# A change to a kernel

A Trainium2 kernel in raw Bass. Each change is traced through the code before it is run; then its result is given, and at the end why.

## The inputs

From the reference program:

~~~python
kernel_name = 'mk_seq_preln_d2_jaxref_r8_2a11ef'
~~~

The reference program's inputs, by name, type and shape:

~~~text
L0_attn_x: float32 [1, 1024, 256]
L0_attn_Wq: float32 [256, 256]
L0_attn_bq: float32 [256]
L0_attn_Wk: float32 [256, 256]
L0_attn_bk: float32 [256]
L0_attn_Wv: float32 [256, 256]
L0_attn_bv: float32 [256]
L0_attn_Wo: float32 [256, 256]
L0_attn_bo: float32 [256]
L0_ffn_wq_gate: int32 [704, 256]
L0_ffn_s_gate: float32 [704]
L0_ffn_wq_up: int32 [704, 256]
L0_ffn_s_up: float32 [704]
L0_ffn_wq_down: int32 [256, 704]
L0_ffn_s_down: float32 [256]
L1_attn_Wq: float32 [256, 256]
L1_attn_Wk: float32 [256, 256]
L1_attn_Wv: float32 [256, 256]
L1_attn_Wo: float32 [256, 256]
L1_ffn_gate_w: float32 [256, 768]
L1_ffn_up_w: float32 [256, 768]
L1_ffn_down_w: float32 [768, 256]
L1_ffn_gate_scale: float32 [768]
L1_ffn_up_scale: float32 [768]
L1_ffn_down_scale: float32 [256]
~~~

## The kernel

This version passes the check below. Parts that the changes do not touch are left out, as marked.

~~~python
from contextlib import ExitStack
import numpy as np
import concourse.bass as bass
from concourse import mybir
P = 128
T, C = 1024, 256
NH, HD = 16, 16
HID0, HID1 = 704, 768
NT = T // P
CH = 512
NC = T // CH
CJ = C // P
G = 4
NG = NH // G
TPC = CH // P
LAYERS = 2
HT = 6
NEG = -3.0e38
EPS = 1e-5
ZERO_POINT = 128.0
SCALE = float(HD) ** -0.5
F32, BF16, FP16, I32 = mybir.dt.float32, mybir.dt.bfloat16, mybir.dt.float16, mybir.dt.int32
ALU = mybir.AluOpType
ACT = mybir.ActivationFunctionType
AX_X = mybir.AxisListType.X
Q_PARTS = (0, 0, 0, 1, 1, 2)
K_PARTS = (2, 0, 1, 0, 1, 0)
QK_ROWS = len(Q_PARTS) * HD
ALIBI_ROWS = (3, 0)
MAX_ROWS = 2
K_MAX = [QK_ROWS + a for a in ALIBI_ROWS]
K_EXP = [k + MAX_ROWS for k in K_MAX]
def qk_job(n):
    return n // 2 % CJ, n // (2 * CJ), n % 2
N_QK = CJ * NC * 2
def hid_rows(layer, ht):
    return min(P, (HID0, HID1)[layer] - ht * P)
def ring_a_jobs():
    jobs = []
    for L in range(LAYERS):
# ... lines 41 to 52 left out
    for L in range(LAYERS):
# ... lines 54 to 66 left out
A_AT = {job: n for n, job in enumerate(ring_a_jobs())}
B_AT = {job: n for n, job in enumerate(ring_b_jobs())}
def max_items(c):
    items = []
    if c > 0:
        items += [(qt, 0, (h,), 0, CH * c) for qt in range(TPC) for h in range(G)]
    for qt in reversed(range(TPC)):
        keys = P * (qt + 1)
        per = CH // keys
        items += [(qt, 1, tuple(range(h, h + per)), CH * c, keys) for h in range(0, G, per)]
    return items
CGS = [(0, 0), (1, 0), (2, 0), (0, 1), (1, 1), (2, 1), (3, 1), (3, 0)]
N_CG = len(CGS)
M_BANKS = 3
T_LAG = 2
TURN_AHEAD = 5
FIRST_HALF_AFTER = 5
QK_FIRST = 2
V_FIRST = (5, 2)
FIRST_TURN_AHEAD = 7
W1_AFTER = 4
FIRST_MAX_BEFORE = 6
PV_LAG = 1
W8_DOWN_AT = 3
def attention_order():
    entries = []
    waiting = []
    for cg in range(N_CG):
        for n, it in enumerate(max_items(CGS[cg][1])):
            entries.append(("max", cg, it))
            if waiting and n == T_LAG:
                entries.append(("turn", waiting.pop()))
        waiting.append(cg)
    entries.append(("turn", waiting.pop()))
    order, done = [], 0
    def upto(n):
        nonlocal done
        while done < min(n, len(entries)):
            order.append(entries[done])
            done += 1
    turned = {e[1]: n + 1 for n, e in enumerate(entries) if e[0] == "turn"}
    def wide(s):
        cg, kt = exp_steps()[s]
        return (CH - max(kt * P - CGS[cg][1] * CH, 0)) / CH
# ... lines 111 to 115 left out
    def pace(w):
        here = max(y for x, y in needed if x <= w)
        for x0, y0 in needed:
            for x1, y1 in needed:
                if x0 <= w < x1:
                    here = max(here, y0 + (y1 - y0) * (w - x0) / (x1 - x0))
        return int(here)
    at = 0.0
    for s in range(len(exp_steps())):
        upto(pace(at))
        order.append(("exp", s, 0))
# ... lines 127 to 131 left out
        at += wide(s)
    upto(len(entries))
    for s in range(len(exp_steps()) - PV_LAG, len(exp_steps())):
        order.append(("pv", s))
    return order
def exp_steps():
    return [(cg, kt) for cg in range(N_CG) for kt in range(TPC * (CGS[cg][1] + 1))]
STEPS = exp_steps()
ORDER = attention_order()
N_MAX = sum(e[0] in ("max", "turn") for e in ORDER)
LAST_STEP = {cg: max(s for s, x in enumerate(STEPS) if x[0] == cg) for cg in range(N_CG)}
def step_span(s):
    cg, kt = STEPS[s]
    g, c = CGS[cg]
    return g, c, kt, max(kt * P - c * CH, 0), kt * P >= c * CH
STEEP = [h for h in range(NH) if (P - 1) * 2.0 ** (-0.5 * (h + 1)) > 80.0]
TRI = [s for s in range(len(STEPS)) if step_span(s)[4]]
TRI_AT = {s: n for n, s in enumerate(TRI)}
N_TRI = len(TRI)
def alibi_tail():
# ... lines 152 to 157 left out
    for _ in range(3):
        part = rest.astype(bf16)
        rows.append(part)
        rest = rest - part.astype(np.float32)
    rows += [np.ones((NH, T), bf16)] * (MAX_ROWS + ALIBI_ROWS[0])
    return np.stack(rows)
def two_layer_kernel(nc, a, out, tail):
    with ExitStack() as ctx:
        def sb(name, shape, dt):
            return ctx.enter_context(nc.sbuf_tensor(name, shape, dt))
        def sem(name):
            return ctx.enter_context(nc.semaphore(name))
        ps = ctx.enter_context(nc.psum_tensor("ps", [P, 8, CH], F32))
# ... lines 171 to 176 left out
        qS = sb("qS", [P, NC, NH, CH], BF16)
        kS = sb("kS", [P, NH, T], BF16)
        v1 = sb("v1", [P, NT, NH, 2 * HD], F32)
        prob = sb("prob", [P, 3, G, CH], F32)
        oT = sb("oT", [P, NG, T], F32)
        onT = sb("onT", [P, 2, CJ, P], F32)
        rec = sb("rec", [P, 2, NH], F32)
        mx = sb("mx", [P, 2, TPC, G, 2], F32)
        mm = sb("mm", [P, 2, TPC * G], F32)
        mneg = sb("mneg", [P, 2, 2, G, TPC], BF16)
# ... lines 187 to 190 left out
        w1T = sb("w1T", [P, 4, CJ, C], F32)
        bqk = sb("bqk", [P, 2, CJ], F32)
        bv = sb("bv", [P, CJ], F32)
        bo = sb("bo", [P, C], F32)
        flat = prob[:, :, :, :].rearrange("p r g q -> p (r g q)")
        after_lead = 2 * HT * C + CJ * HID0
        slot_words = 3 * CH // 2
        in_xn = xn[:, :, :].rearrange("p t i -> p (t i)")
        def half_words(words):
            return words.bitcast(BF16).rearrange("p (r q) -> p r q", r=3)
        part_slots = [parts[:, n] for n in range(4)]
        part_slots += [half_words(flat[:, after_lead + n * slot_words:after_lead + (n + 1) * slot_words]) for n in range(2)]
        part_slots += [half_words(in_xn[:, n * slot_words:(n + 1) * slot_words]) for n in range(2)]
        g0 = flat[:, 0:2 * HT * C].rearrange("p (m k i) -> p m k i", m=2, k=HT)
        d0 = flat[:, 2 * HT * C:2 * HT * C + CJ * HID0].rearrange("p (j i) -> p j i", j=CJ)
        s0 = sb("s0", [P, 2, HT], F32)
        sd0 = sb("sd0", [P, CJ], F32)
        gu0T = sb("gu0T", [P, 2, CJ, HID0], F32)
        d0T = sb("d0T", [P, HT, C], F32)
        w8 = oT[:, :, :].rearrange("p g t -> p (g t)")[:, 0:CJ * HID1]
        w8m = oT[:, :, :].rearrange("p g t -> p (g t)")[:, CJ * HID1:2 * CJ * HID1]
        w8_down = [parts[:, 2 * n:2 * n + 2].rearrange("p n r q -> p (n r q)").bitcast(F32) for n in range(2)]
        gu1 = sb("gu1", [P, 2, CJ, HID1], FP16)
        w0p = gu1[:, :, :, :].rearrange("p m j i -> p (m j i)").bitcast(F32)[:, 0:2 * CJ * C].rearrange(
            "p (m j i) -> p m j i", m=2, j=CJ)
        d1 = w0[:, :, :, :].rearrange("p m j i -> p (m j i)").bitcast(BF16)[:, 0:HT * C].rearrange("p (k i) -> p k i", k=HT)
        s1 = sb("s1", [P, 2, HT], F32)
        sd1 = sb("sd1", [P, C], F32)
        stats = sb("stats", [P, NT, 6], F32)
        mv = sb("mv", [P, NT, 2], F32)
        ve = sb("ve", [P, NT], F32)
        rstd = sb("rstd", [P, NT], F32)
        nhalf = sb("nhalf", [P, NT], F32)
        warm = sb("warm", [P, 1], F32)
        ident = sb("ident", [P, P], F32)
        identb = sb("identb", [P, P], BF16)
        mask_q = sb("mask_q", [P, P], BF16)
        junk = sb('junk', [P, 4], BF16)
        wide_mask = sb('wide_mask', [P, CH], BF16)
        mask_k = sb("mask_k", [P, P], BF16)
        q_flat = qS[:, :, :, :].rearrange("p c h t -> p (c h t)")
        fT = q_flat.bitcast(F32)[:, 0:HT * T].rearrange("p (k t) -> p k t", k=HT)
        f3 = [q_flat[:, n * HT * T:(n + 1) * HT * T].rearrange("p (k t) -> p k t", k=HT) for n in range(2)] + [kS[:, 0:HT]]
        f_whole, f_rest = prob[:, :, 0], prob[:, :, 1]
        y = prob[:, :, 2, 0:C]
        sg = rest
        x_in = [sem(f"x_in{h}") for h in range(2)]
        w0_in, wvo_in = sem("w0_in"), sem("wvo_in")
        w0_turned = sem("w0_turned")
        b0_in, bvo_in = sem("b0_in"), sem("bvo_in")
        w1_in = sem("w1_in")
        ffn0_in = sem("ffn0_in")
        ffn1s_in = sem("ffn1s_in")
        w8_in = sem("w8_in")
        tail_in = sem("tail_in")
        a_full, a_free = sem("a_full"), sem("a_free")
        b_full, b_free = sem("b_full"), sem("b_free")
        s_full, s_free = sem("s_full"), sem("s_free")
        m_full, m_free = sem("m_full"), sem("m_free")
        tri_done = sem("tri_done")
        pv_done, o_taken = sem("pv_done"), sem("o_taken")
        consts, consts_step = sem("consts"), sem("consts_step")
        stats_done, rstd_done, xn_done = sem("stats_done"), sem("rstd_done"), sem("xn_done")
        rstd_step = sem("rstd_step")
        dve_step = sem("dve_step")
        hi_done, mid_done, lo_done = sem("hi_done"), sem("mid_done"), sem("lo_done")
        stacked = [sem(f"stacked{n}") for n in range(N_QK)]
        mneg_done, mT_done = sem("mneg_done"), sem("mT_done")
        m_stacked = [sem(f"m_stacked{k}") for k in range(2)]
        ones_k = sem("ones_k")
        ffn0_w = sem("ffn0_w")
        w8_exp, w8_round = sem("w8_exp"), sem("w8_round")
        bo_done = sem("bo_done")
        x_biased = sem("x_biased")
        f_done = sem("f_done")
# ... lines 266 to 269 left out
        stored = sem("stored")
        ctx.enter_context(nc.allow_non_contiguous_dma(reason="biases and scales, a few elements per partition"))
        block = ctx.enter_context(nc.Block())
        N_STEP = len(STEPS)
        def attn_w(L, m):
            if L == 0:
                return w0p[:, m] if m < 2 else w0[:, m]
            return w1T[:, m]
        def by_dim(row):
            return row.rearrange("p (m h d) -> p m d h", m=CJ, d=HD)
        def dim_first(row):
            return row.rearrange("p (m d h) -> p m d h", m=CJ, d=HD)
        @block.sync
        def _(sp):
            xin = a["L0_attn_x"].rearrange("o (t p) c -> p (o t) c", p=P)
            for h in range(2):
                sp.dma_start(x[:, 4 * h:4 * h + 4, :], xin[:, 4 * h:4 * h + 4, :]).then_inc(x_in[h], 16)
            sp.dma_start(kS[QK_ROWS:K_EXP[0], :, :], tail[0:ALIBI_ROWS[0] + MAX_ROWS]).then_inc(tail_in, 16)
            sp.dma_start(q_flat[QK_ROWS:K_MAX[0]], tail[ALIBI_ROWS[0] + MAX_ROWS:].rearrange("r h t -> r (h t)")).then_inc(tail_in, 16)
            full = HID0 // P
            for m, n in enumerate(("gate", "up")):
# ... lines 291 to 302 left out
            def spread(L, k):
                mt, c, w = qk_job(k)
                heads = slice(mt * NH // CJ, (mt + 1) * NH // CJ)
                for part, done in enumerate((hi_done, mid_done, lo_done)):
                    sp.wait_ge(done, L * N_QK + k + 1)
                    for r, stands in enumerate((Q_PARTS, K_PARTS)[w]):
                        if stands == part:
                            rows = slice(r, QK_ROWS, len(Q_PARTS))
                            dst = qS[rows, c, heads, :] if w == 0 else kS[rows, heads, c * CH:(c + 1) * CH]
                            sp.dma_start(dst, part_slots[k][:, part]).then_inc(stacked[k], 16)
            def spread_max(L, cg):
                g, c = CGS[cg]
                sp.wait_ge(mT_done, L * N_CG + cg + 1)
                sp.dma_start(qS[K_MAX[L]:K_EXP[L], c, g * G:(g + 1) * G, :], mT[:, cg % 2, :]).then_inc(m_stacked[cg % 2], 16)
            for L in range(LAYERS):
                for k in range(N_QK):
                    if (L, k) == (0, W1_AFTER):
                        for m, n in enumerate(("Wq", "Wk", "Wv", "Wo")):
                            sp.dma_start(w1r[:, m], a[f"L1_attn_{n}"].rearrange("(j p) i -> p j i", p=P)).then_inc(w1_in, 16)
                    if k == FIRST_MAX_BEFORE:
                        spread_max(L, 0)
                    spread(L, k)
                for cg in range(1, N_CG):
                    spread_max(L, cg)
                if L == 0:
                    sp.wait_ge(pv_done, N_STEP)
                    sp.dma_start(kS[K_MAX[1]:K_EXP[1], :, :], tail[ALIBI_ROWS[0]:ALIBI_ROWS[0] + MAX_ROWS]).then_inc(ones_k, 16)
            yout = out.rearrange("o (t p) c -> p (o t) c", p=P)
            for t in range(NT):
                sp.wait_ge(x_final, t + 1)
                sp.dma_start(yout[:, t, :], x[:, t, :]).then_inc(stored, 16)
            sp.wait_ge(stored, 16 * NT)
        @block.gpsimd
        def _(pool):
            k = [0]
            def chain(ins):
                ins.then_inc(consts_step, 1)
                k[0] += 1
                pool.wait_ge(consts_step, k[0])
            nc.gpsimd.memset(v1[:, :, :, HD:2 * HD], 1.0)
            nc.gpsimd.memset(nhalf[:], -0.5)
            nc.gpsimd.memset(ident[:], 0.0)
            nc.gpsimd.memset(identb[:], 0.0)
            nc.gpsimd.memset(mask_q[:], 0.0)
            nc.gpsimd.memset(wide_mask[:], 0.0)
            chain(nc.gpsimd.memset(mask_k[:], 0.0))
            for m in (ident, identb):
                nc.gpsimd.affine_select(out=m[:], in_=m[:], compare_op=ALU.not_equal, fill=1.0, base=0,
                                        pattern=[[-1, P]], channel_multiplier=1)
            nc.gpsimd.affine_select(out=mask_q[:], in_=mask_q[:], compare_op=ALU.is_ge, fill=NEG, base=0,
                                    pattern=[[-1, P]], channel_multiplier=1)
            nc.gpsimd.affine_select(out=mask_k[:], in_=mask_k[:], compare_op=ALU.is_ge, fill=NEG, base=0,
                                    pattern=[[1, P]], channel_multiplier=-1).then_inc(consts, 1)
            def round_columns(w, top, dst, cols):
                chain(nc.gpsimd.tensor_scalar(top[:, cols], top[:, cols], 2.0 ** -6, 1.5 * 2.0 ** 20, ALU.max, ALU.mult))
                chain(nc.gpsimd.tensor_tensor(w[:, cols], w[:, cols], top[:, cols], ALU.add))
                chain(nc.gpsimd.tensor_tensor(w[:, cols], w[:, cols], top[:, cols], ALU.subtract))
                chain(nc.gpsimd.tensor_scalar(top[:, cols], w[:, cols], 0.55 * 2.0 ** 120, 0.0, ALU.mult, ALU.mult))
                return nc.gpsimd.tensor_tensor(dst[:, cols], w[:, cols], top[:, cols], ALU.add)
            def round_down(quarter):
                if quarter == 0:
                    pool.wait_ge(w8_exp, 3)
                wide = HT * C // NG
                ins = round_columns(w8_down[0], w8_down[1], d1[:, :, :].rearrange("p k i -> p (k i)"),
                                    slice(quarter * wide, (quarter + 1) * wide))
                if quarter == NG - 1:
                    ins.then_inc(w8_round, 1)
            def cut_triangles(L):
                for s in TRI:
                    g, c, kt, off, _ = step_span(s)
                    if L == 1 and c == NC - 1 and off == 0:
                        round_down(g)
                    n = L * N_STEP + s
                    for pair in range(G // 2):
                        pool.wait_ge(s_free, 2 * n + pair + 1)
                        square = prob[:, n % 3, 2 * pair:2 * pair + 2, off:off + P]
                        nc.gpsimd.affine_select(out=square, in_=square, compare_op=ALU.is_ge, fill=0.0, base=0,
                                                pattern=[[0, 2], [1, P]], channel_multiplier=-1).then_inc(tri_done, 1)
            def rstd_of(n):
                half = slice(4 * (n % 2), 4 * (n % 2) + 4)
                pool.wait_ge(stats_done, n + 1)
                nc.gpsimd.tensor_scalar(ve[:, half], mv[:, half, 1], EPS, None, ALU.add).then_inc(rstd_step, 1)
                pool.wait_ge(rstd_step, n + 1)
                nc.gpsimd.tensor_tensor(rstd[:, half], ve[:, half], nhalf[:, half], ALU.pow).then_inc(rstd_done, 1)
            rstd_of(0)
            rstd_of(1)
            pool.wait_ge(rstd_done, 2)
            pool.wait_ge(ffn0_in, 16 * 10)
            for m in range(2):
                for ht in range(HT):
                    r = hid_rows(0, ht)
                    w = g0[0:r, m, ht]
                    if m * HT + ht and (r < P or ht == 0):
                        pool.wait_ge(ffn0_w, m * HT + ht)
                    nc.gpsimd.tensor_scalar(w, w.bitcast(I32), -ZERO_POINT, s0[0:r, m, ht:ht + 1], ALU.add, ALU.mult).then_inc(ffn0_w, 1)
            pool.wait_ge(ffn0_w, 2 * HT)
            for j in range(CJ):
                nc.gpsimd.tensor_scalar(d0[:, j], d0[:, j].bitcast(I32), -ZERO_POINT, sd0[:, j:j + 1], ALU.add, ALU.mult).then_inc(ffn0_w, 1)
            for m, n in enumerate(("gate", "up")):
                pool.dma_start(s1[:, m], a[f"L1_ffn_{n}_scale"].rearrange("(k p) -> p k", p=P)).then_inc(ffn1s_in, 16)
# ... lines 403 to 405 left out
            for t in range(NT):
                nc.gpsimd.tensor_tensor(x[:, t], x[:, t], bo[:], ALU.add).then_inc(x_biased, 1)
            cut_triangles(0)
            rstd_of(2)
# ... lines 410 to 424 left out
            for n in range(4):
                pool.wait_ge(stacked[n], 16 * len(Q_PARTS) * 2)
            pool.dma_start(w8_down[0].rearrange("p (j i) -> p j i", j=HT), w8_src[2]).then_inc(w8_in, 16)
            cut_triangles(1)
            rstd_of(6)
            rstd_of(7)
            for n in range(NC * HT):
                span = slice(n // HT * CH, (n // HT + 1) * CH)
                pool.wait_ge(f_left, n + 1)
                pool.wait_ge(f_mid, n + 1)
                nc.gpsimd.tensor_tensor(f3[2][:, n % HT, span], f_rest[:, n % 3], f3[1][:, n % HT, span], ALU.subtract).then_inc(f_lo, 1)
        @block.tensor
        def _(pe):
            def take_a(job):
                n = A_AT[job]
                if n >= 4:
                    pe.wait_ge(a_free, n - 3)
                return ps[:, n % 4]
            def take_b(job):
                n = B_AT[job]
                if n >= 4:
                    pe.wait_ge(b_free, n - 3)
                return ps[:, 4 + n % 4]
            def projection_v(L, t):
                bank = take_a(("v", L, t))
                for j in range(CJ):
                    mmi = nc.tensor.matmul(bank[:, 0:C], xnT[:, j, t * P:(t + 1) * P], attn_w(L, 2)[:, j, :],
                                           start=j == 0, stop=j == CJ - 1)
                mmi.then_inc(a_full, 1)
            def ln_transposes(job, ln, half, L, take, full):
                for t in range(TPC * half, TPC * (half + 1)):
                    bank = take((job, L, t))
                    pe.wait_ge(xn_done, ln * NT + t + 1)
                    for j in range(CJ):
                        mmi = nc.tensor.transpose(bank[:, j * P:(j + 1) * P], xn[:, t, j * P:(j + 1) * P], ident[:])
                    mmi.then_inc(full, 1)
            def turn_w1(m):
                bank = take_a(("w1T", m))
                if m == 0:
                    pe.wait_ge(w1_in, 16 * 4)
                for jo in range(CJ):
                    for ji in range(CJ):
                        mmi = nc.tensor.transpose(bank[:, ji * C + jo * P:ji * C + (jo + 1) * P],
                                                  w1r[:, m, jo, ji * P:(ji + 1) * P], ident[:])
                mmi.then_inc(a_full, 1)
            def turn_gate_up(m, k):
                bank = take_a((("gateT", "upT")[m], k))
                pe.wait_ge(ffn0_w, m * HT + 2 * k + 2)
                for i in range(2):
                    r = hid_rows(0, 2 * k + i)
                    for j in range(CJ):
                        mmi = nc.tensor.transpose(bank[:, j * C + i * P:j * C + i * P + r],
                                                  g0[0:r, m, 2 * k + i, j * P:(j + 1) * P], ident[0:r, 0:r])
                mmi.then_inc(a_full, 1)
            def turn_down(k):
                bank = take_a(("downT", k))
                pe.wait_ge(ffn0_w, 2 * HT + CJ)
                for i in range(2):
                    r = hid_rows(0, 2 * k + i)
                    for j in range(CJ):
                        mmi = nc.tensor.transpose(bank[0:r, i * C + j * P:i * C + (j + 1) * P],
                                                  d0[:, j, (2 * k + i) * P:(2 * k + i) * P + r], ident[:])
                mmi.then_inc(a_full, 1)
            def side_job(L, n):
                if n < NT:
                    projection_v(L, n)
                elif L == 0 and n < NT + HT:
                    turn_gate_up((n - NT) // (HT // 2), (n - NT) % (HT // 2))
                elif L == 0 and n < NT + HT + HT // 2:
                    turn_down(n - NT - HT)
                elif L == 0 and n < NT + HT + HT // 2 + 4:
                    turn_w1(n - NT - HT - HT // 2)
            def max_scores(L, n, cg, item):
                g, c = CGS[cg]
                qt, part, heads, key0, keys = item
                bank = ps[:, 4 + n % M_BANKS]
                for i, h in enumerate(heads):
                    span = bank[:, i * keys:(i + 1) * keys]
                    mmi = nc.tensor.matmul(span, qS[0:K_MAX[L], c, g * G + h, qt * P:(qt + 1) * P],
                                           kS[0:K_MAX[L], g * G + h, key0:key0 + keys], start=True, stop=part == 0)
                    if part == 1:
                        mmi = nc.tensor.matmul(span[:, keys - P:keys], identb[:], mask_q[:], start=False, stop=True)
                mmi.then_inc(m_full, 1)
            def exp_scores(L, s, pair):
                g, c, kt, off, diagonal = step_span(s)
                n = 2 * (L * N_STEP + s) + pair
                if n >= 2:
                    pe.wait_ge(s_free, n - 1)
                for i in range(2):
                    h = g * G + 2 * pair + i
                    bank = ps[:, 2 * (n % 2) + i]
                    masked = diagonal and L == 0 and h in STEEP
                    mmi = nc.tensor.matmul(bank[:, off:CH], kS[0:K_EXP[L], h, kt * P:(kt + 1) * P],
                                           qS[0:K_EXP[L], c, h, off:CH], start=True, stop=not masked)
                    if masked:
                        mmi = nc.tensor.matmul(bank[:, off:off + P], identb[:], mask_k[:], start=False, stop=True)
                mmi.then_inc(s_full, 1)
            def times_v(L, s):
                g, c, kt, off, diagonal = step_span(s)
                cg = STEPS[s][0]
                n = L * N_STEP + s
                if diagonal:
                    pe.wait_ge(tri_done, 2 * (L * N_TRI + TRI_AT[s] + 1))
                else:
                    pe.wait_ge(s_free, 2 * (n + 1))
                if kt == 0 and L * N_CG + cg >= 1:
                    pe.wait_ge(o_taken, L * N_CG + cg)
                bank = ps[:, 7]
                for h in range(G):
                    mmi = nc.tensor.matmul(bank[32 * h:32 * h + 32, off:CH], v1[:, kt, g * G + h, :],
                                           prob[:, n % 3, h, off:CH], start=kt == 0, stop=s == LAST_STEP[cg])
                mmi.then_inc(pv_done, 1)
            def attention(L):
                m_n = L * N_MAX
                pe.wait_ge(b_free, B_AT["on", L, 0])
                side = V_FIRST[L]
                ready = set()
                for n_entry, entry in enumerate(ORDER):
                    if entry[0] == "max":
                        _, cg, item = entry
                        g, c = CGS[cg]
                        for n in range(N_QK):
                            mt, nc_, _w = qk_job(n)
                            if mt == g * CJ // NG and nc_ <= c and n not in ready:
                                pe.wait_ge(stacked[n], 16 * len(Q_PARTS) * (L + 1))
                                ready.add(n)
                        if m_n - L * N_MAX >= M_BANKS or L:
                            pe.wait_ge(m_free, m_n - M_BANKS + 1)
                        max_scores(L, m_n, cg, item)
                        m_n += 1
                        if ("exp", 0, 0) in ORDER[n_entry:]:
                            side_job(L, side)
                            side += 1
                    elif entry[0] == "turn":
                        cg = entry[1]
                        pe.wait_ge(m_free, m_n - M_BANKS + 1)
                        pe.wait_ge(mneg_done, L * N_CG + cg + 1)
                        nc.tensor.transpose(ps[0:2 * G * TPC, 4 + m_n % M_BANKS, 0:P // 2].bitcast(BF16),
                                            mneg[:, cg % 2].rearrange("p s h t -> p (s h t)"), identb[:]).then_inc(m_full, 1)
                        m_n += 1
                    elif entry[0] == "exp":
                        cg, kt = STEPS[entry[1]]
                        if entry[1:] == (0, 0):
                            pe.wait_ge(a_free, A_AT["onT", L, 0])
                        if kt == 0 and entry[2] == 0:
                            pe.wait_ge(m_stacked[cg % 2], 16 * (L * N_CG // 2 + cg // 2 + 1))
                        exp_scores(L, entry[1], entry[2])
                    else:
                        times_v(L, entry[1])
            def out_projection(L):
                pe.wait_ge(m_free, (L + 1) * N_MAX)
                pe.wait_ge(o_taken, (L + 1) * N_CG)
                pe.wait_ge(s_free, 2 * (L + 1) * N_STEP)
                for t in range(NT + 2):
                    if t < NT:
                        bank = take_b(("on", L, t))
                        for g in range(NG):
                            mmi = nc.tensor.transpose(bank[:, g * P:(g + 1) * P], oT[:, g, t * P:(t + 1) * P], ident[:])
                        mmi.then_inc(b_full, 1)
                    if 1 <= t <= NT:
                        bank = take_a(("onT", L, t - 1))
                        pe.wait_ge(b_free, B_AT["on", L, t - 1] + 1)
                        for j in range(CJ):
                            mmi = nc.tensor.transpose(bank[:, j * P:(j + 1) * P], xn[:, t - 1, j * P:(j + 1) * P], ident[:])
                        mmi.then_inc(a_full, 1)
                    if t >= 2:
                        bank = take_b(("wo", L, t - 2))
                        pe.wait_ge(a_free, A_AT["onT", L, t - 2] + 1)
                        for j in range(CJ):
                            mmi = nc.tensor.matmul(bank[:, 0:C], onT[:, t % 2, j], attn_w(L, 3)[:, j, :], start=j == 0, stop=j == CJ - 1)
                        mmi.then_inc(b_full, 1)
            def ffn(L):
# ... lines 597 to 600 left out
                for c in range(NC):
                    for ht in range(HT):
# ... lines 603 to 605 left out
                        for m, (name, take, full) in enumerate((("gate", take_a, a_full), ("up", take_b, b_full))):
                            bank = take((name, L, c, ht))
                            if L == 0 and ht == 0:
                                pe.wait_ge(a_free, A_AT["ffnT", L, (c + 1) * TPC - 1] + 1)
                            if L == 1 and ht == 0:
                                pe.wait_ge(b_free, B_AT["ffnT", L, (c + 1) * TPC - 1] + 1)
                            if L == 0:
# ... lines 613 to 673 left out
        def _(act):
# ... lines 675 to 679 left out
            def bank_a(job):
                n = A_AT[job]
                act.wait_ge(a_full, n + 1)
                return ps[:, n % 4]
            def drain_transposed(job, L, tiles=range(NT)):
                for t in tiles:
                    bank = bank_a((job, L, t))
                    nc.scalar.copy(xnT[:, :, t * P:(t + 1) * P], bank[:, 0:C].rearrange("p (j t) -> p j t", j=CJ)).then_inc(a_free, 1)
            def qk_parts(L):
                def middle(m):
                    act.wait_ge(b_free, B_AT["qk", L, m] + 1)
                    nc.scalar.copy(part_slots[m][:, 1], rest[:, m % 2]).then_inc(mid_done, 1)
                for n in range(N_QK + 1):
# ... lines 693 to 695 left out
                    if n < N_QK:
# ... lines 697 to 699 left out
                        if L:
                            act.wait_ge(stacked[n], 16 * len(Q_PARTS) * L)
                        bias = bqk[:, w, mt:mt + 1] if L == 0 else 0.0
                        nc.scalar.activation(part_slots[n][:, 0], ps[:, 4 + job % 4], ACT.Identity, bias=bias).then_inc(hi_done, 1)
                    if n >= 1 and n != QK_FIRST:
                        middle(n - 1)
# ... lines 706 to 709 left out
            for L in range(LAYERS):
# ... lines 711 to 719 left out
                if L == 0:
# ... lines 721 to 734 left out
                    for m in range(4):
                        bank = bank_a(("w1T", m))
                        if m < 2:
                            for j in range(CJ):
                                ins = nc.scalar.copy(dim_first(w1T[:, m, j]), by_dim(bank[:, j * C:(j + 1) * C]))
                            ins.then_inc(a_free, 1)
                        else:
                            nc.scalar.copy(w1T[:, m].rearrange("p j o -> p (j o)"), bank).then_inc(a_free, 1)
                nc.scalar.activation(warm[:], nhalf[:, 0:1], ACT.Exp)
                def take_o(s):
                    cg = STEPS[s][0]
                    if s == LAST_STEP[cg]:
                        if L == 1 and cg == 0:
                            act.wait_ge(w8_round, 2)
                        act.wait_ge(pv_done, L * N_STEP + s + 1)
                        g, c = CGS[cg]
                        nc.scalar.copy(oT[:, g, c * CH:(c + 1) * CH], ps[:, 7]).then_inc(o_taken, 1)
                for s in range(N_STEP):
                    off = step_span(s)[3]
# ... lines 754 to 756 left out
                    if s == 2:
                        for k in (4, 5):
                            act.wait_ge(stacked[k], 16 * len(Q_PARTS) * (L + 1))
                    for pair in range(G // 2):
                        m = 2 * n + pair
                        act.wait_ge(s_full, m + 1)
                        nc.scalar.activation(prob[:, n % 3, 2 * pair:2 * pair + 2, off:CH],
                                             ps[:, 2 * (m % 2):2 * (m % 2) + 2, off:CH], ACT.Exp, scale=SCALE).then_inc(s_free, 1)
                    if s >= PV_LAG:
                        take_o(s - PV_LAG)
# ... lines 767 to 774 left out
                def transposed_half(half):
                    tiles = range(TPC * half, TPC * (half + 1))
                    if L == 0:
                        drain_transposed("ffnT", L, tiles)
                        return
                    for t in tiles:
                        job = B_AT["ffnT", L, t]
                        act.wait_ge(b_full, job + 1)
                        nc.scalar.copy(xhl[:, :, 0, t * P:(t + 1) * P],
                                       ps[:, 4 + job % 4, 0:C].rearrange("p (j t) -> p j t", j=CJ)).then_inc(fx_hi, 1)
                def hidden_hi(n):
                    if n >= 0:
                        act.wait_ge(f_done, NC * HT + n + 1)
                        nc.scalar.copy(f3[0][:, n % HT, n // HT * CH:(n // HT + 1) * CH], f_whole[:, n % 3]).then_inc(f_hi, 1)
                def hidden_mid(n):
                    if n >= 0:
                        act.wait_ge(f_left, n + 1)
                        nc.scalar.copy(f3[1][:, n % HT, n // HT * CH:(n // HT + 1) * CH], f_rest[:, n % 3]).then_inc(f_mid, 1)
# ... lines 793 to 809 left out
                if L == 1:
                    hidden_hi(NC * HT - 1)
                    hidden_mid(NC * HT - 2)
                    hidden_mid(NC * HT - 1)
        @block.vector
        def _(dve):
            k = [0]
            def chain(ins):
                ins.then_inc(dve_step, 1)
                k[0] += 1
            def settle():
                dve.wait_ge(dve_step, k[0])
            def bank_b(job):
                n = B_AT[job]
                dve.wait_ge(b_full, n + 1)
                return ps[:, 4 + n % 4]
            def ln_stats(t):
                chain(nc.vector.bn_stats(stats[:, t], x[:, t]))
                settle()
                ins = nc.vector.bn_aggr(mv[:, t], stats[:, t])
                if t % 4 == 3:
                    ins.then_inc(stats_done, 1)
            def ln_normalise(ln, half):
                dve.wait_ge(rstd_done, 2 * ln + half + 1)
                dve.wait_ge(stats_done, 2 * ln + half + 1)
                for t in range(TPC * half, TPC * (half + 1)):
                    nc.vector.tensor_scalar(xn[:, t], x[:, t], mv[:, t, 0:1], rstd[:, t:t + 1],
                                            ALU.subtract, ALU.mult).then_inc(xn_done, 1)
            def round_w8(n):
                dve.wait_ge(w8_in, 16 * (n + 1))
                if n:
                    dve.wait_ge(w8_round, n)
                w, top = (w8, w8m) if n < 2 else w8_down
                nc.vector.tensor_scalar(top.bitcast(I32), w.bitcast(I32), 0x7F800000, None, ALU.bitwise_and).then_inc(w8_exp, 1)
            def add_to_x(job, L, t):
                bank = bank_b((job, L, t))
                ins = nc.vector.tensor_tensor(x[:, t], bank[:, 0:C], x[:, t], ALU.add)
                return ins
            def attention(L):
                m_n = L * N_MAX
                left = {}
                for entry in ORDER:
                    if entry[0] == "max":
                        _, cg, (qt, part, heads, key0, keys) = entry
                        slot = cg % 2
                        dve.wait_ge(m_full, m_n + 1)
                        src = ps[:, 4 + m_n % M_BANKS, 0:len(heads) * keys].rearrange("p (h k) -> p h k", h=len(heads))
                        if m_n >= 3:
                            dve.wait_ge(m_free, m_n - 2)
                        if part == 1 and len(heads) == 1:
                            ins = nc.vector.tensor_tensor_reduce(
                                ps[:, 4 + m_n % M_BANKS, 0:keys], ps[:, 4 + m_n % M_BANKS, 0:keys], wide_mask[:, CH - keys:CH], 1.0, NEG,
                                ALU.add, ALU.max, mx[:, slot, qt, heads[0]:heads[0] + 1, part])
                        else:
                            ins = nc.vector.tensor_reduce(mx[:, slot, qt, heads[0]:heads[-1] + 1, part], src, AX_X, ALU.max)
                        ins.then_inc(m_free, 1)
                        m_n += 1
                        left[cg] = left.get(cg, len(max_items(CGS[cg][1]))) - 1
                        if left[cg] == 0:
                            negate_max(L, cg, m_n)
                    elif entry[0] == "turn":
                        n = L * N_CG + entry[1]
                        if (L, entry[1]) == (1, W8_DOWN_AT):
                            round_w8(2)
                        dve.wait_ge(m_full, m_n + 1)
                        if n >= 2:
                            dve.wait_ge(m_stacked[n % 2], 16 * (n // 2))
                        nc.vector.tensor_copy(mT[:, entry[1] % 2], ps[0:2 * G * TPC, 4 + m_n % M_BANKS, 0:P // 2].bitcast(BF16)).then_inc(mT_done, 1)
                        dve.wait_ge(mT_done, n + 1)
                        nc.vector.engine_nop().then_inc(m_free, 1)
                        m_n += 1
            def negate_max(L, cg, m_n):
                slot = cg % 2
                dve.wait_ge(m_free, m_n)
                both = mx[:, slot].rearrange("p t h s -> p (t h) s")
                if CGS[cg][1]:
                    chain(nc.vector.tensor_tensor(mm[:, slot], both[:, :, 0], both[:, :, 1], ALU.max))
                    settle()
                    top = mm[:, slot].rearrange("p (t h) -> p h t", h=G)
                else:
                    top = both[:, :, 1].rearrange("p (t h) -> p h t", h=G)
                chain(nc.vector.tensor_scalar(mneg[:, slot, 0], top, -1.0, None, ALU.mult))
                settle()
                nc.vector.scalar_tensor_tensor(mneg[:, slot, 1], top, -1.0, mneg[:, slot, 0],
                                               ALU.mult, ALU.subtract).then_inc(mneg_done, 1)
            dve.wait_ge(x_in[0], 16)
            for t in range(0, TPC):
                ln_stats(t)
            dve.wait_ge(x_in[1], 16)
            ln_stats(TPC)
            ln_stats(TPC + 1)
# ... lines 901 to 903 left out
            for L in range(LAYERS):
# ... lines 905 to 907 left out
                for n in range(N_QK + 1):
                    if n < N_QK:
# ... lines 910 to 914 left out
                        bias = bqk[:, w, mt:mt + 1] if L == 0 else 0.0
                        nc.vector.scalar_tensor_tensor(rest[:, n % 2], bank, bias, part_slots[n][:, 0],
                                                       ALU.add, ALU.subtract).then_inc(b_free, 1)
                    if n >= 1:
                        m = n - 1
                        dve.wait_ge(mid_done, L * N_QK + m + 1)
                        nc.vector.tensor_tensor(part_slots[m][:, 2], rest[:, m % 2], part_slots[m][:, 1], ALU.subtract).then_inc(lo_done, 1)
                if L == 0:
                    bank = bank_b(("bias",))
                    dve.wait_ge(bvo_in, 16 * 2)
                    nc.vector.tensor_tensor(bo[:], bank[:, 0:C], bo[:], ALU.add).then_inc(bo_done, 1)
                    dve.wait_ge(bo_done, 1)
                    nc.vector.engine_nop().then_inc(b_free, 1)
                attention(L)
                if L == 0:
                    dve.wait_ge(x_biased, NT)
                for t in range(NT + 2):
                    if t < NT:
                        bank = bank_b(("on", L, t)).rearrange("p (h d) -> p h d", h=NH)
                        chain(nc.vector.reciprocal(rec[:, t % 2].unsqueeze(2), bank[:, :, HD:HD + 1]))
                        settle()
                        nc.vector.tensor_tensor(xn[:, t].rearrange("p (h d) -> p h d", h=NH), bank[:, :, 0:HD],
                                                rec[:, t % 2].unsqueeze(2).to_broadcast([P, NH, HD]), ALU.mult).then_inc(b_free, 1)
                    if t >= 2:
# ... lines 939 to 943 left out
                def transposed_half(half):
                    for t in range(TPC * half, TPC * (half + 1)):
                        bank = bank_b(("ffnT", L, t))[:, 0:C].rearrange("p (j t) -> p j t", j=CJ)
                        dve.wait_ge(fx_hi, t + 1)
                        nc.vector.tensor_tensor(xhl[:, :, 1, t * P:(t + 1) * P], bank, xhl[:, :, 0, t * P:(t + 1) * P],
                                                ALU.subtract).then_inc(b_free, 1)
                def hidden_left(n):
                    if n >= 0:
                        dve.wait_ge(f_hi, n + 1)
                        if n >= 3:
                            dve.wait_ge(f_lo, n - 2)
                        nc.vector.tensor_tensor(f_rest[:, n % 3], f_whole[:, n % 3], f3[0][:, n % HT, n // HT * CH:(n // HT + 1) * CH],
                                                ALU.subtract).then_inc(f_left, 1)
                if L == 1:
                    transposed_half(0)
                ln_normalise(2 * L + 1, 1)
                for c in range(NC):
                    for ht in range(HT):
                        if L == 0 and ht == 2:
                            round_w8(c)
                        if L == 1 and (c, ht) == (0, 1):
                            transposed_half(1)
                        r = hid_rows(L, ht)
# ... lines 967 to 969 left out
                        if L == 0:
                            ins = nc.vector.tensor_tensor(fT[0:r, ht, c * CH:(c + 1) * CH], bank[0:r], sg[0:r, n % 2], ALU.mult)
                        else:
                            k1 = n - NC * HT
# ... lines 974 to 976 left out
                            ins = nc.vector.scalar_tensor_tensor(f_whole[:, k1 % 3], bank[0:r], s1[:, 1, ht:ht + 1], sg[:, n % 2],
                                                                 ALU.mult, ALU.mult)
                        ins.then_inc(f_done, 1)
                        dve.wait_ge(f_done, n + 1)
                        nc.vector.engine_nop().then_inc(b_free, 1)
                        if L == 1:
                            hidden_left(k1 - 1)
                if L == 1:
                    hidden_left(NC * HT - 1)
                for t in range(NT):
# ... lines 987 to 994 left out
                    else:
                        bank = bank_b(("down", L, t))
                        nc.vector.tensor_tensor(y[:, t % 3], bank[:, 0:C], sd1[:], ALU.mult).then_inc(y_done, 1)
                        dve.wait_ge(y_done, t + 1)
                        nc.vector.tensor_tensor(x[:, t], y[:, t % 3], x[:, t], ALU.add).then_inc(x_final, 1)
                        if t < NT - 4:
                            nc.vector.engine_nop().then_inc(b_free, 1)
_INS = ["L0_attn_x", "L0_attn_Wq", "L0_attn_bq", "L0_attn_Wk", "L0_attn_bk", "L0_attn_Wv", "L0_attn_bv", "L0_attn_Wo",
        "L0_attn_bo", "L0_ffn_wq_gate", "L0_ffn_s_gate", "L0_ffn_wq_up", "L0_ffn_s_up", "L0_ffn_wq_down",
        "L0_ffn_s_down", "L1_attn_Wq", "L1_attn_Wk", "L1_attn_Wv", "L1_attn_Wo", "L1_ffn_gate_w", "L1_ffn_up_w",
        "L1_ffn_down_w", "L1_ffn_gate_scale", "L1_ffn_up_scale", "L1_ffn_down_scale"]
def kernel(**inputs):
# ... lines 1007 to 1010 left out
    for name in _INS:
        arr = np.ascontiguousarray(inputs[name])
        arrays[f"in_{name}"] = arr
        aps[name] = nc.dram_tensor(f"in_{name}", arr.shape, mybir.dt.from_np(arr.dtype), kind="ExternalInput").ap()
    arrays["alibi_tail"] = alibi_tail()
    tail = nc.dram_tensor("alibi_tail", arrays["alibi_tail"].shape, BF16, kind="ExternalInput").ap()
    out = nc.dram_tensor("out", (1, T, C), F32, kind="ExternalOutput").ap()
# ... lines 1018 to 1021 left out
~~~

## The check

Each version is built for the chip and then run in the instruction-level simulator with its race detector on. The run must end, and the outputs must be finite and agree with the reference within bounds. A version can fail by a data race, a semaphore race, a deadlock, NaN or inf, wrong values, a read of memory that it has not written, or a refusal by the build. The simulator fills memory that was never written with NaN and refuses most reads of bytes that still belong to an earlier tile.

## Change 1, to the kernel above

~~~diff
--- before.py
+++ after.py
@@ -224,9 +224,7 @@
         warm = sb("warm", [P, 1], F32)
         ident = sb("ident", [P, P], F32)
         identb = sb("identb", [P, P], BF16)
-        mask_q = sb("mask_q", [P, P], BF16)
-        junk = sb('junk', [P, 4], BF16)
-        wide_mask = sb('wide_mask', [P, CH], BF16)
+        mask_q = sb("mask_q", [P, CH], BF16)
         mask_k = sb("mask_k", [P, P], BF16)
         q_flat = qS[:, :, :, :].rearrange("p c h t -> p (c h t)")
         fT = q_flat.bitcast(F32)[:, 0:HT * T].rearrange("p (k t) -> p k t", k=HT)
@@ -344,12 +342,12 @@
             nc.gpsimd.memset(ident[:], 0.0)
             nc.gpsimd.memset(identb[:], 0.0)
             nc.gpsimd.memset(mask_q[:], 0.0)
-            nc.gpsimd.memset(wide_mask[:], 0.0)
             chain(nc.gpsimd.memset(mask_k[:], 0.0))
             for m in (ident, identb):
                 nc.gpsimd.affine_select(out=m[:], in_=m[:], compare_op=ALU.not_equal, fill=1.0, base=0,
                                         pattern=[[-1, P]], channel_multiplier=1)
-            nc.gpsimd.affine_select(out=mask_q[:], in_=mask_q[:], compare_op=ALU.is_ge, fill=NEG, base=0,
+            triangle = mask_q[:, CH - P:CH]
+            nc.gpsimd.affine_select(out=triangle, in_=triangle, compare_op=ALU.is_ge, fill=NEG, base=0,
                                     pattern=[[-1, P]], channel_multiplier=1)
             nc.gpsimd.affine_select(out=mask_k[:], in_=mask_k[:], compare_op=ALU.is_ge, fill=NEG, base=0,
                                     pattern=[[1, P]], channel_multiplier=-1).then_inc(consts, 1)
@@ -501,9 +499,9 @@
                 for i, h in enumerate(heads):
                     span = bank[:, i * keys:(i + 1) * keys]
                     mmi = nc.tensor.matmul(span, qS[0:K_MAX[L], c, g * G + h, qt * P:(qt + 1) * P],
-                                           kS[0:K_MAX[L], g * G + h, key0:key0 + keys], start=True, stop=part == 0)
-                    if part == 1:
-                        mmi = nc.tensor.matmul(span[:, keys - P:keys], identb[:], mask_q[:], start=False, stop=True)
+                                           kS[0:K_MAX[L], g * G + h, key0:key0 + keys], start=True, stop=part == 0 or len(heads) == 1)
+                    if part == 1 and len(heads) > 1:
+                        mmi = nc.tensor.matmul(span[:, keys - P:keys], identb[:], mask_q[:, CH - P:CH], start=False, stop=True)
                 mmi.then_inc(m_full, 1)
             def exp_scores(L, s, pair):
                 g, c, kt, off, diagonal = step_span(s)
@@ -853,15 +851,12 @@
                         _, cg, (qt, part, heads, key0, keys) = entry
                         slot = cg % 2
                         dve.wait_ge(m_full, m_n + 1)
-                        src = ps[:, 4 + m_n % M_BANKS, 0:len(heads) * keys].rearrange("p (h k) -> p h k", h=len(heads))
-                        if m_n >= 3:
-                            dve.wait_ge(m_free, m_n - 2)
+                        scores = ps[:, 4 + m_n % M_BANKS, 0:len(heads) * keys]
+                        top = mx[:, slot, qt, heads[0]:heads[-1] + 1, part]
                         if part == 1 and len(heads) == 1:
-                            ins = nc.vector.tensor_tensor_reduce(
-                                ps[:, 4 + m_n % M_BANKS, 0:keys], ps[:, 4 + m_n % M_BANKS, 0:keys], wide_mask[:, CH - keys:CH], 1.0, NEG,
-                                ALU.add, ALU.max, mx[:, slot, qt, heads[0]:heads[0] + 1, part])
+                            ins = nc.vector.tensor_tensor_reduce(scores, scores, mask_q[:, CH - keys:CH], 1.0, NEG, ALU.add, ALU.max, top)
                         else:
-                            ins = nc.vector.tensor_reduce(mx[:, slot, qt, heads[0]:heads[-1] + 1, part], src, AX_X, ALU.max)
+                            ins = nc.vector.tensor_reduce(top, scores.rearrange("p (h k) -> p h k", h=len(heads)), AX_X, ALU.max)
                         ins.then_inc(m_free, 1)
                         m_n += 1
                         left[cg] = left.get(cg, len(max_items(CGS[cg][1]))) - 1
~~~

### Trace

1. Hunks in order.
 - Allocation: `mask_q` goes from `[P, P]` to `[P, CH]` BF16; `junk` and `wide_mask` disappear.
 - Pool constants: the `wide_mask` memset goes; `affine_select` for the triangle now works on `mask_q[:, CH - P:CH]`.
 - PE `max_scores`: the identity-times-mask matmul is now issued only for `part == 1 and len(heads) > 1`, with rhs `mask_q[:, CH - P:CH]`; `stop` is also true for single-head items. Banks 4 to 6.
 - DVE `attention`: the wait `m_free >= m_n - 2` is removed; `src` is replaced by `scores` and `top`; the in-place `tensor_tensor_reduce` takes `mask_q[:, CH - keys:CH]` in place of zeros.

2. Space and names. `mask_q` grows from 256 to 1024 bytes per partition; 8 and 1024 bytes are given back, so the total falls by 264 bytes. `wide_mask` has no remaining printed use, and `junk` had none in the printed lines. Some regions are left out, so a use there cannot be excluded by reading.

3. Mask contents. `nc.gpsimd.memset(mask_q[:], 0.0)` now covers all 512 columns. The select has base 0, channel multiplier 1 and pattern `[-1, P]`: at partition p and local column i the test is p - i >= 0, otherwise NEG. So columns 0 to 383 are zero, and column 384 + i holds NEG where key i lies after query p. Are any bytes of the wide tensor unwritten? No, the memset takes the whole tensor.

4. Order inside Pool. The memset of `mask_q` precedes the chained memset of `mask_k`, whose completion Pool waits for (`consts_step` 1) before any select. The Trainium skill's GPSIMD page says core k serves the same 16 partitions in each instruction and takes its share of N before N+1, and that completion requires all eight cores. The select reads and writes the same partitions, so no cross-core bytes are involved. The chain count still starts at 1, because the removed memset carried no increment.

5. Which items take the new path? `per = CH // keys`. For qt = 3, keys = 512, per = 1; qt = 2, keys = 384, per = 1; qt = 1, keys = 256, per = 2; qt = 0, keys = 128, per = 4. So the single-head diagonal items have 512 or 384 keys, and the rest keep the PE mask.
 - 512: `mask_q[:, 0:512]`, triangle at 384 to 511, which is keys - P to keys.
 - 384: `mask_q[:, 128:512]`, triangle at local 256 to 383, again keys - P to keys.
 - 256 and 128: the PE adds columns 384 to 511, a [128, 128] rhs, onto `span[:, keys - P:keys]`.
 Off-diagonal items have one head but part 0, so they go to `tensor_reduce` without a mask, as they should. PE and DVE test the same two quantities, so no item is masked twice or left unmasked.

6. Accumulation flags. For a single diagonal head, `start=True`, `stop=True` on the only matmul; `part == 0 or len(heads) == 1` gives it. For two or four heads the first matmul has stop false and the mask matmul follows with `start=False, stop=True` before the next head begins. Nothing is left open, and `mmi` is always bound to the last matmul issued for `m_full`.

7. Arithmetic. The instruction forms score + mask in fp32, scaled by 1.0, and takes the max from NEG. The bf16 rounding of -3.0e38 stays finite, and adding a score of ordinary size does not overflow. Key i = p is always kept, so every row has a real maximum. This equals what the identity matmul produced in PSUM.

8. Operands. One tensor input is in PSUM and one in SBUF, within the limit of one PSUM tensor input per VectorE instruction that the skill's PSUM page gives. The output is fp32 in place, 4-byte elements. `mask_q[:, 128:512]` starts 256 bytes in, aligned for bf16. `top` with one head is [P, 1], the same slice as before. The in-place write touches only columns 0 to keys of that bank; is the masked bank read by anybody later? The next use of that bank is a PE write with `start=True`, or the turn's transpose.

9. The removed wait. It held DVE at item n until `m_free >= n - 2`, meaning DVE's own item n-3 had finished. What did it protect: bank (4 + n % 3), written in place by DVE at n-3? PE waits `m_free >= m_n - M_BANKS + 1` = n - 2 before writing item n, for local n >= 3 in layer 0 and for every item in layer 1; the turn has the same wait. DVE then waits `m_full >= n + 1`. Try n = 3: PE waits m_free 1, writes bank 4, m_full becomes 4, DVE waits 4. A middle n = 20: PE waits 18, DVE waits m_full 21. The first item of layer 1, n = N_MAX: PE waits N_MAX - 2. So the order survives through PE; n = 0, 1, 2 never had the wait.

10. Did that wait also order `mx`? Items of one group write distinct (qt, head, part) columns. `negate_max` waits `m_free >= m_n` before reading them. Reuse of slot cg % 2 comes at cg + 2: group cg's turn is placed after item `T_LAG` of group cg + 1; PE waits `mneg_done` before that turn's `m_full`, and DVE waits for that. The last reader of `mx` is therefore complete before the overwrite. Across layers the same turn entry sits at the end.

11. DVE reading `mask_q`: who orders it after Pool's select? The PE wait on `consts` is in left-out text. On printed lines, DVE's `ln_normalise` waits `rstd_done`, incremented by Pool instructions queued after both mask selects; Pool is per-core FIFO with all-core completion, so that wait covers the write. Nothing on Pool rewrites `mask_q`, so PE and DVE are only concurrent readers.

12. Ranking. No fault emerged. The riskiest new access is DVE's read of the triangle; `dve.wait_ge(rstd_done, 2 * ln + half + 1)` closes it, with PE's `m_free` wait replacing the removed one. The remaining doubt lies in left-out lines. The forecast is that the version should pass.

Verdict before the run: it passes the check (chance of passing: 90 in 100).

### Result

The version passed the check. It also gave the right result on a Trainium2 chip.

## Why change 1 passed

A near version read memory that it had not written, or went out of bounds:

~~~text
RuntimeError: Attempt to read data for sbuf tensor mx (id: 18) accessed memory that's partially uninitialized
~~~

From that version to this one (the hunks that bear on the fault; 3 others are left out):

~~~diff
--- before.py
+++ after.py
@@ -854,11 +852,10 @@
                         slot = cg % 2
                         dve.wait_ge(m_full, m_n + 1)
-                        src = ps[:, 4 + m_n % M_BANKS, 0:len(heads) * keys].rearrange("p (h k) -> p h k", h=len(heads))
-                        if m_n >= 3:
-                            dve.wait_ge(m_free, m_n - 2)
+                        scores = ps[:, 4 + m_n % M_BANKS, 0:len(heads) * keys]
+                        top = mx[:, slot, qt, heads[0]:heads[-1] + 1, part]
                         if part == 1 and len(heads) == 1:
-                            ins = nc.vector.tensor_tensor_scan(ps[:, 4 + m_n % M_BANKS, 0:keys], ps[:, 4 + m_n % M_BANKS, 0:keys], wide_mask[:, CH - keys:CH], NEG, ALU.max, ALU.max)
+                            ins = nc.vector.tensor_tensor_reduce(scores, scores, mask_q[:, CH - keys:CH], 1.0, NEG, ALU.add, ALU.max, top)
                         else:
-                            ins = nc.vector.tensor_reduce(mx[:, slot, qt, heads[0]:heads[-1] + 1, part], src, AX_X, ALU.max)
+                            ins = nc.vector.tensor_reduce(top, scores.rearrange("p (h k) -> p h k", h=len(heads)), AX_X, ALU.max)
                         ins.then_inc(m_free, 1)
                         m_n += 1
~~~

The easiest place to break is the destination of the single-head diagonal maxima. `max_items` gives `per` 1 at `qt` 3 (512 keys) and 2 (384 keys), so 8 of the 16 part-1 entries of an `mx` slot come only from the special branch.

In the near version that branch issued `tensor_tensor_scan` from and into the PSUM bank, with no `mx` operand, yet still incremented `m_free`. `negate_max` waits only on that count and then reads `both[:, :, 1]`. Eight entries were unwritten, which fits "mx ... partially uninitialized". The first reader is likely the `tensor_scalar` into `mneg[:, slot, 0]` for `cg` 0, whose `c` is 0; the message names only `mx`.

Here `ins = nc.vector.tensor_tensor_reduce(..., ALU.add, ALU.max, top)` names `top`, the `mx` slice, as its reduced output. With `tensor_reduce` on the other items, every entry read is written before `m_free` reaches `m_n`. The rule comes from the code and the message: a semaphore counts a finished instruction, not the buffer it was meant to fill.

The mask also holds. `mask_q[:, CH - keys:CH]` ends with the triangle at `keys - P` to `keys`, and PE skips its mask for exactly the one-head items. The removed DVE wait is covered by PE's `m_free` wait before `m_full`. The same version was right on the chip.

The trace in hindsight. Steps 5, 8 and 10 decide it: one-head items get the mask once, `top` is the old `mx` slice, and the entries are distinct. The trace did not single out an unwritten `mx` as the main risk; step 12 ranked the triangle read first. Step 9's counts recount correctly: item n waits for `m_free` n - 2.

Step 11 rested on left-out lines: the only printed call of `ln_normalise` stands after `attention(L)`, so the call that would order the first mask read is not printed, nor is PE's wait on `consts`. The race-checked pass settles that doubt for the simulator. Step 2's doubt about unseen uses of `junk` or `wide_mask` is settled by the build.

To carry over. When a reduction is swapped for another instruction that still increments the same semaphore, check that some operand names the buffer the later reader uses, for every item that takes that branch.
